# A change to a kernel

A Trainium2 kernel in raw Bass. Each change is traced through the code before it is run; then its result is given, and at the end why.

## The inputs

From the reference program:

~~~python
kernel_name = 'mk_lm_tower_d1_tok_ids256_r4_664faf'
~~~

The reference program's inputs, by name, type and shape:

~~~text
x: int32 [2, 2048]
L0_tok_emb_2: float32 [125000, 64]
L0_tok_emb_3: float32 [125000, 64]
L0_tok_emb_4: float32 [125000, 64]
L0_attn_Wk1: float32 [64, 64]
L0_attn_bk1: float32 [64]
L0_attn_Wk2: float32 [64, 64]
L0_attn_bk2: float32 [64]
L0_attn_Wq1: float32 [64, 64]
L0_attn_bq1: float32 [64]
L0_attn_Wq2: float32 [64, 64]
L0_attn_bq2: float32 [64]
L0_attn_Wv: float32 [64, 64]
L0_attn_bv: float32 [64]
L0_attn_ln_w: float32 [64]
L0_attn_ln_b: float32 [64]
L0_attn_Wo: float32 [64, 64]
L0_attn_bo: float32 [64]
L0_ffn_w1s: float32 [255, 64]
L0_ffn_b1s: float32 [255]
L0_ffn_w2s: float32 [255, 64, 64]
L0_ffn_b2s: float32 [255, 64]
~~~

## The kernel

This version passes the check below. Parts that the changes do not touch are left out, as marked.

~~~python
from contextlib import ExitStack
import concourse.bass as bass
from concourse import mybir
F32 = mybir.dt.float32
BF16 = mybir.dt.bfloat16
I32 = mybir.dt.int32
ALU = mybir.AluOpType
ACT = mybir.ActivationFunctionType
AXX = mybir.AxisListType.X
P = 128
B, T, D = 2, 2048, 64
K = 64
VOCAB = 125000
PRIME = 31
EPS = 1e-5
NT = B * T // P
TB = T // P
GT = 4
HP = GT // 2
NG = NT // GT
GN = GT * P
HN = HP * P
PAR = 64
NW = 9
GW = 32
TOKEN = 2 * D
PW = 2 * D + 2
CH = 4
NB = 3
S = P // 2
ND = PAR // 2
UNIT = 8
FU = PAR // UNIT
SU = 3
NU = FU + SU + 1
OVP = 72
OVD = OVP // 2
SLOTS = PAR * NT * P
OV0 = PAR * S
FAR = 1 << 16
BEYOND = 1 << 20
TWO_PI = 6.283185
ROUND = 12582912.0
GUESS = 1585597824.0
W01, W23, W45, W7, W6 = 0, 2, 10, 42, 106
NBLK = 170
CLS = 5 * D + GW
COLUMNS = [("ID", P), ("MASK", P), ("IOTA", P), ("FREQ", 1), ("OFF", 1), ("ANGLE", 1), ("ROUND", 1), ("EPS", NG // B * 3 * GT), ("W1", P), ("W2", P),
           ("WV", D), ("WO", D), ("HH", P), ("TREE", P), ("CLASS", P), ("B1", 1), ("B2K", 1), ("B2Q", 1), ("BNODE", 1),
           ("LNW", 1), ("LNB", 1), ("BV", D), ("BO", D), ("MEANROW", P), ("TURN", 1), ("KEEP", 1), ("LEAST", 1), ("LATER1", 1), ("LATER2", 1),
           ("SEL", 5 * P), ("TOKEN", NT), ("RANK", OVP)]
C = {}
C_ALL = 0
# ... lines 54 to 56 left out
def summed(g):
    return GT - (g * GT + GT) // TB + g * GT // TB
class Chain:
    def __init__(self, eng, sem):
        self.eng, self.sem, self.n = eng, sem, 0
    def put(self, ins):
        self.n += 1
        ins.then_inc(self.sem, 1)
    def settle(self):
        self.eng.wait_ge(self.sem, self.n)
def build(nc, x, emb2, emb3, emb4, small, nodes, paths, turns, out):
    with ExitStack() as ctx:
        def sb(name, shape, dt=F32):
            return ctx.enter_context(nc.sbuf_tensor(name, shape, dt))
        def psum(name, shape):
            return ctx.enter_context(nc.psum_tensor(name, shape, F32))
        def sem(name):
            return ctx.enter_context(nc.semaphore(name))
        def sems(names):
            return [sem(n) for n in names.split()]
        xq0 = psum("xq0", [P, 512])
        hs0 = psum("hs0", [P, 512])
# ... lines 79 to 82 left out
        cw = sb("cw", [P, C_ALL])
        def const(name, rows=P, n=None):
            return cw[0:rows, C[name]:C[name] + (n or dict(COLUMNS)[name])]
        ident, mask, iota = const("ID"), const("MASK"), const("IOTA")
# ... lines 87 to 116 left out
        xov = sb("xov", [P, OVD, PW])
# ... lines 118 to 122 left out
        bits = sb("bits", [P, HN], BF16)
        h2 = pay[:, :, D:TOKEN]
        one = sb("one", [P, NT, PAR], BF16)
        lsum = sb("lsum", [P, PAR], BF16)
        lpart = sb("lpart", [P, PAR], BF16)
        row0 = sb("row0", [P, GT])
        idx1 = sb("idx1", [P, NT], I32)
        wf = sb("wf", [P, NBLK, D])
        path = sb("path", [D + 1, PAR, GW])
        xs = pages[:, 0:ND * PW].rearrange("p (a w) -> p a w", w=PW)
        spare = pages[:, ND * PW:]
        xo = spare[:, 0:4 * PW].rearrange("p (n w) -> p n w", n=4)
        yo = spare[:, 4 * PW:4 * PW + 4 * D].rearrange("p (n d) -> p n d", n=4)
        yTs = spare[:, 1024:1024 + 2 * P]
        vq = sb("vq", [P, OVD])
        wov = sb("wov", [P, SU, UNIT, CLS])
        wlast = att[:].rearrange("p (m d) -> p m d", m=UNIT)
        plast = sb("plast", [D + 1, 2, UNIT, GW])
        x1 = feat[:].rearrange("p a b s -> p (a b s)")[:, 0:NB * 4 * P].rearrange("p (b t s) -> p b t s", b=NB, t=4)
        xb = sb("xb", [P, NB, 4, P])
# ... lines 143 to 147 left out
        zT = scratch[:].rearrange("p (b c s) -> p b c s", b=2, c=5)
        roi = sb("roi", [P, ND], I32)
        rot = sb("rot", [P, CH])
        iov = sb("iov", [P, OVD], I32)
        io4 = sb("io4", [P, 4], I32)
        onesf = sb("onesf", [P, PAR])
        cnt, oca, ocb, oce, occ, exc, cu, cv = (sb(n, [PAR, 1]) for n in ("cnt", "oca", "ocb", "oce", "occ", "exc", "cu", "cv"))
        ge1, page1 = (sb(n, [PAR, OVP]) for n in ("ge1", "page1"))
        ub, vb = (sb(n, [PAR, P]) for n in ("ub", "vb"))
        rowf = sb("rowf", [P, OVD])
        valid = sb("valid", [P, OVD])
        ovx = sb("ovx", [P, OVD], I32)
        ovq = sb("ovq", [P, 4], I32)
        pgi = sb("pgi", [1, OVP + 2], I32)
        slots = nc.dram_tensor("slots", (SLOTS, PW), F32, kind="Internal").ap()
        s_ids, s_ident, s_small, s_wf, s_slot0, s_path = sems("s_ids s_ident s_small s_wf s_slot0 s_path")
        s_xs = [sem(f"s_xs{c}") for c in range(ND // CH)]
        g_clear, dv = sems("g_clear dv")
        d_ids, p_ids, d_idx, d_fold, p_fold, d_wvt, p_wp, d_ready = sems("d_ids p_ids d_idx d_fold p_fold d_wvt p_wp d_ready")
        g_emb = [sem(f"g_emb{g}") for g in range(NG)]
        g_scat = [sem(f"g_scat{g}") for g in range(NG)]
        d_ln1, d_phase, d_mask, d_state, d_keep, d_h2, d_xf = sems("d_ln1 d_phase d_mask d_state d_keep d_h2 d_xf")
        d_bits, d_one, d_rank, d_slot, d_count = sems("d_bits d_one d_rank d_slot d_count")
        p_xT, p_q, p_hid, p_sc, p_phk, p_phq, p_inc, p_y, p_wp2 = sems("p_xT p_q p_hid p_sc p_phk p_phq p_inc p_y p_wp2")
        p_kft, p_hT, p_node, p_mis, p_rank = sems("p_kft p_hT p_node p_mis p_rank")
        a_xp, a_xT, a_hid, a_tk, a_tq, a_turn, a_sin, a_kft, a_yT, a_fT, a_pay = sems(
            "a_xp a_xT a_hid a_tk a_tq a_turn a_sin a_kft a_yT a_fT a_pay")
        p_cnt, d_ovc, p_ovi, d_cmp, p_pg, d_pg, d_ovx = sems("p_cnt d_ovc p_ovi d_cmp p_pg d_pg d_ovx")
        g_ovs, g_ovq, g_load, g_xov, g_all, d_xo, d_vq, d_iov = sems("g_ovs g_ovq g_load g_xov g_all d_xo d_vq d_iov")
        s_wov = [sem(f"s_wov{n}") for n in range(SU)]
        s_plast, s_ploop, s_wlast, s_step = sems("s_plast s_ploop s_wlast s_step")
        p_x, a_xb, a_x, p_lg, a_lg, a_act, d_g, a_g16, d_gr, a_gr16, d_gT = sems("p_x a_xb a_x p_lg a_lg a_act d_g a_g16 d_gr a_gr16 d_gT")
        p_g, d_z, p_mm, a_y, p_y2, d_y = sems("p_g d_z p_mm a_y p_y2 d_y")
        d_yo, g_out, g_ov, g_turn, g_step = sems("d_yo g_out g_ov g_turn g_step")
        def bc_mid(ap, shape):
            return ap.unsqueeze(1).to_broadcast(shape)
        def tile(t):
            return slice(t * P, (t + 1) * P)
        def columns(n, count=1):
            return slice(n * S, (n + count) * S)
        def double_rows(u, n):
            return xs[:, 4 * u + n, :] if u < FU else xov[:, 4 * (u - FU) + n, :] if u < NU - 1 else xo[:, n, :]
        def page_path(u, m, looped):
            return path[:, UNIT * u + m, :] if u < FU else wov[0:D + 1, u - FU, m, 5 * D:] if u < NU - 1 else plast[:, looped, m, :]
        def page_weights(u, m, c):
            return (wov[:, u - FU] if u < NU - 1 else wlast)[:, m, c * D:(c + 1) * D]
        def tiles(g):
            return slice(g * GT, (g + 1) * GT)
        def half(h):
            return slice(h * D, (h + 1) * D)
        ids = x.rearrange("b t -> (b t)")
        xps, qps = xq0[:, 0:HN], xq0[:, HN:2 * HN]
# ... lines 200 to 207 left out
        backps = mr[:, 0:4 * D].rearrange("p (j h d) -> p j h d", j=2, h=2)
        ovps = sc[:].rearrange("p a b -> p (a b)")
        rows_out = out.rearrange("b t d -> (b t) d")
        block = ctx.enter_context(nc.Block())
        @block.sync
        def _(sp):
            rows = ids.rearrange("(n p) -> n p", p=P)
            sp.dma_start(xi[0:NT, 3:3 + P], rows).then_inc(s_ids, 16)
            sp.dma_start(cw[:, P:C_ALL], small[:, P:C_ALL]).then_inc(s_small, 16)
            flat = slots[0:OV0].rearrange("(q a) d -> q (a d)", q=P)
            quarter = (NBLK + 3) // 4
            width, zero = OV0 // P * PW, wf[:].rearrange("p b d -> p (b d)")[:, NBLK * D - OV0 // P * PW // 2:]
            sp.wait_ge(g_clear, 1)
            for n in range(2):
                w = width // 2
                sp.wait_ge(g_emb[n], 16 * 3 * GT)
                sp.dma_start(flat[:, n * w:(n + 1) * w], zero[:, 0:w]).then_inc(s_slot0, 16)
            for n in range(4):
                b0, b1 = n * quarter, min(NBLK, (n + 1) * quarter)
                sp.wait_ge(g_emb[n + 2], 16 * 3 * GT)
                if n == 2:
                    sp.wait_ge(s_slot0, 32)
                sp.dma_start(wf[:, b0:b1, :].rearrange("p b d -> p (b d)"), nodes[:, b0 * D:b1 * D]).then_inc(s_wf, 16)
            sp.wait_ge(g_emb[6], 16 * 3 * GT)
            sp.dma_start(path[:].rearrange("p a w -> p (a w)"), paths).then_inc(s_path, 16)
            for g in range(NG):
                sp.wait_ge(g_scat[g], 16 * GT)
            first = slots[0:OV0].rearrange("(q a) d -> q a d", q=S)
            for c in range(ND // CH):
                for h in range(2):
                    sp.dma_start(xs[h * S:(h + 1) * S, c * CH:(c + 1) * CH, :],
                                 first[:, h * ND + c * CH:h * ND + (c + 1) * CH, :]).then_inc(s_xs[c], 16)
            sp.wait_ge(d_pg, 1)
            nt = sp.value_load(pgi[0:1, OVP + 1:OVP + 2], min_val=1, max_val=OVD // 4 - SU - 1)
            def classes(first):
                return [sp.value_load(pgi[0:1, bass.ds(first + m, 1)], min_val=0, max_val=PAR - 1) for m in range(UNIT)]
            def weights(c):
                return turns[bass.ds(c * P, P), 0:5 * D]
            def columns_of(c):
                return turns[bass.ds(c * P, D + 1), 5 * D:CLS]
            for u in range(SU):
                for m, c in enumerate(classes(u * UNIT)):
                    sp.dma_start(wov[:, u, m, :], turns[bass.ds(c * P, P), :]).then_inc(s_wov[u], 16)
            last = classes(SU * UNIT)
            for m, c in enumerate(last):
                sp.dma_start(plast[:, 0, m, :], columns_of(c)).then_inc(s_plast, 16)
            for m, c in enumerate(last):
                sp.dma_start(wlast[:, m, :], weights(c)).then_inc(s_wlast, 16)
            with sp.Fori(0, nt) as j:
                later = classes(j * UNIT + (SU + 1) * UNIT)
                sp.wait_ge(p_lg, j + NU)
                sp.sem_inc(s_step, 1)
                for m, c in enumerate(later):
                    sp.dma_start(plast[:, 1, m, :], columns_of(c)).then_inc(s_ploop, 16)
                sp.wait_ge(p_mm, j + NU)
                sp.sem_inc(s_step, 1)
                for m, c in enumerate(later):
                    sp.dma_start(wlast[:, m, :], weights(c)).then_inc(s_wlast, 16)
        @block.gpsimd
        def _(pool):
            pool.memset(wf[:].rearrange("p b d -> p (b d)")[:, NBLK * D - OV0 // P * PW // 2:], 0.0).then_inc(g_clear, 1)
            pool.memset(pay[:, :, TOKEN:PW], 0.0).then_inc(g_clear, 1)
            pool.memset(xov[:, NT:OVD, :], 0.0)
            def gather(g):
                for t in range(g * GT, (g + 1) * GT):
                    for j, table in enumerate((emb2, emb3, emb4)):
                        pool.indirect_dma_start(emb[:, t, j, :], None, table,
                                                bass.IndirectOffsetOnAxis(idx[:, j, t:t + 1], 0)).then_inc(g_emb[g], 16)
            def scatter(g):
                pool.wait_ge(d_slot, g + 1)
                pool.wait_ge(a_pay, g + 1)
                for t in range(g * GT, (g + 1) * GT):
                    pool.indirect_dma_start(slots, bass.IndirectOffsetOnAxis(idx1[:, t:t + 1], 0), pay[:, t, :], None,
                                            bounds_check=SLOTS - 1, oob_is_err=False).then_inc(g_scat[g], 16)
            pool.wait_ge(d_idx, 1)
            for g in range(NG):
                gather(g)
            pool.wait_ge(s_slot0, 32)
            for g in range(NG):
                scatter(g)
            pool.wait_ge(d_ovx, 1)
            for g in range(NG):
                pool.wait_ge(g_scat[g], 16 * GT)
            pool.sem_inc(g_turn, 1)
            for n in range(4 * SU):
                pool.indirect_dma_start(xov[:, n, :].bitcast(I32), None, slots.bitcast(I32), bass.IndirectOffsetOnAxis(ovx[:, n:n + 1], 0),
                                        bounds_check=SLOTS - 1, oob_is_err=False).then_inc(g_ovs, 16)
            pool.wait_ge(d_pg, 1)
            nt = pool.value_load(pgi[0:1, OVP + 1:OVP + 2], min_val=1, max_val=OVD // 4 - SU - 1)
            with pool.Fori(0, nt) as j:
                pool.tensor_copy(ovq[:], ovx[:, bass.ds(j * 4 + 4 * SU, 4)]).then_inc(g_ovq, 1)
                pool.wait_ge(g_ovq, j + 1)
                pool.sem_inc(g_step, 1)
                for n in range(4):
                    pool.indirect_dma_start(xo[:, n, :].bitcast(I32), None, slots.bitcast(I32), bass.IndirectOffsetOnAxis(ovq[:, n:n + 1], 0),
                                            bounds_check=SLOTS - 1, oob_is_err=False).then_inc(g_load, 16)
                pool.wait_ge(g_load, j * 64 + 64)
                pool.tensor_copy(xov[:, bass.ds(j * 4 + 4 * SU, 4), :], xo[:]).then_inc(g_xov, 1)
                pool.wait_ge(g_xov, j + 1)
            pool.sem_inc(g_all, 1)
            def scatter_out(index, rows):
                return pool.indirect_dma_start(rows_out, bass.IndirectOffsetOnAxis(index, 0), rows, None,
                                               bounds_check=B * T - 1, oob_is_err=False)
            for n in range(ND):
                if n % 4 == 0:
                    pool.wait_ge(d_y, n // 4 + 1)
                scatter_out(roi[:, n:n + 1], xs[:, n, D:TOKEN]).then_inc(g_out, 16)
            pool.wait_ge(d_iov, 1)
            for n in range(4 * SU):
                if n % 4 == 0:
                    pool.wait_ge(d_y, FU + n // 4 + 1)
                scatter_out(iov[:, n:n + 1], xov[:, n, D:TOKEN]).then_inc(g_out, 16)
            with pool.Fori(0, nt) as j:
                pool.wait_ge(d_yo, j + 1)
                pool.sem_inc(g_step, 1)
                for n in range(4):
                    scatter_out(io4[:, n:n + 1], yo[:, n, :]).then_inc(g_ov, 16)
                pool.wait_ge(g_ov, j * 64 + 64)
                pool.sem_inc(g_turn, 1)
            pool.wait_ge(g_out, 16 * (ND + 4 * SU))
        @block.scalar
        def _(act):
            act.dma_start(xi[1:NT, 0:3], ids.rearrange("(n p) -> n p", p=P)[0:NT - 1, P - 3:P]).then_inc(s_ids, 16)
            act.dma_start(cw[:, 0:P], small[:, 0:P]).then_inc(s_ident, 16)
            act.wait_ge(s_small, 16)
            def centre(g):
                act.wait_ge(d_ln1, g + 1)
                if g >= 2:
                    act.wait_ge(p_y, g - 1)
                for t in range(GT):
                    ins = act.activation(xp[:, g % 2, t, :], tsum[:, g % 2, t, :], ACT.Identity, bias=nbias[:, t:t + 1], scale=ry[:, t:t + 1])
                ins.then_inc(a_xp, 1)
            def turn_x(g):
                act.wait_ge(p_xT, g + 1)
                act.copy(xT[:, g % 2, :], xps).then_inc(a_xT, 1)
            def hidden(g):
                act.wait_ge(p_hid, g + 1)
                act.activation(hid[:].rearrange("q (a h s) -> q h a s", h=2, s=P), mm[:, :, 0:HN].rearrange("q h (a s) -> q h a s", s=P),
                               ACT.Gelu, bias=const("B1")).then_inc(a_hid, 1)
            def phases(g):
                act.wait_ge(p_phq, g + 1)
                act.activation(ph[:, 1, :], mm[:, 0, :], ACT.Tanh, bias=const("B2Q")).then_inc(a_tq, 1)
                act.wait_ge(p_phk, g + 1)
                act.activation(ph[:, 0, :], mm[:, 1, :], ACT.Tanh, bias=const("B2K")).then_inc(a_tk, 1)
                act.wait_ge(a_tk, g + 1)
                act.wait_ge(a_tq, g + 1)
                act.activation(pu[:].bitcast(I32), ph[:], ACT.Identity, bias=const("OFF"), scale=const("FREQ")).then_inc(a_turn, 1)
            def features(g):
                act.wait_ge(d_phase, g + 1)
                if g >= 2:
                    act.wait_ge(p_y, g - 1)
                act.activation(feat[:, g % 2], pr[:], ACT.Sin, bias=const("ANGLE"), scale=TWO_PI).then_inc(a_sin, 1)
            def turn_k(g):
                act.wait_ge(p_kft, g + 1)
                if g:
                    act.wait_ge(p_inc, g)
                act.copy(kft[:], mm[:, 1, :].rearrange("p (t f) -> p t f", t=GT)).then_inc(a_kft, 1)
            def turn_y(g):
                act.wait_ge(p_y, g + 1)
                if g:
                    act.wait_ge(p_wp2, g)
                act.copy(yT[:], yps).then_inc(a_yT, 1)
            def turn_f(g):
                act.wait_ge(p_hT, g + 1)
                if g:
                    act.wait_ge(p_node, g)
                act.copy(fT[:], hps).then_inc(a_fT, 1)
            def payload(g):
                act.wait_ge(d_xf, g + 1)
                act.wait_ge(g_clear, 2)
                act.copy(pay[:, tiles(g), 0:D], xfin[:]).then_inc(a_pay, 1)
            for k in range(NG + 3):
# ... lines 380 to 394 left out
            def turn_pages(u, j=0):
                act.wait_ge(p_x, j + (u + 1))
                if u >= NB:
                    act.wait_ge(d_z, j * 4 + 4 * (u - NB + 1))
                    act.wait_ge(p_lg, j + (u - NB + 1))
                xT4 = (tp1 if u == 1 else tp)[0:D, :].rearrange("p (a b) -> p a b", a=4)
                act.copy(xb[0:D, u % NB], xT4).then_inc(a_xb, 1)
                return xT4
            def left_half(u, xT4):
                act.copy(x1[0:D, u % NB], xT4)
            def right_half(u, xT4):
                act.copy(x1[D:P, u % NB], xT4).then_inc(a_x, 1)
            def both_halves(u, xT4):
                left_half(u, xT4)
                right_half(u, xT4)
            def gates(u, j=0):
                lg = lgps1 if u == 1 else lgps
                act.wait_ge(p_lg, j + (u + 1))
                if u:
                    act.wait_ge(d_g, j + u)
                act.activation(la[:], lg[:, 0:P], ACT.Abs)
                act.activation(s6[:], lg[:, P:2 * P], ACT.Identity, bias=const("KEEP"), scale=const("TURN")).then_inc(a_lg, 1)
                act.wait_ge(a_lg, j + (u + 1))
                act.activation(ge[:], la[:], ACT.Gelu).then_inc(a_act, 1)
            def split(u, j=0):
                act.wait_ge(d_g, j + (u + 1))
                act.copy(g16[:], g32[:]).then_inc(a_g16, 1)
            def split_rest(u, j=0):
                act.wait_ge(d_gr, j + (u + 1))
                if u:
                    act.wait_ge(d_gT, j + u)
                act.copy(gr16[:], gr32[:]).then_inc(a_gr16, 1)
            def results(u, j=0):
                act.wait_ge(p_mm, j + (u + 1))
                if u:
                    act.wait_ge(p_y2, j + u)
                act.copy(yTs[:], zps).then_inc(a_y, 1)
# ... lines 432 to 462 left out
        def _(pe):
# ... lines 464 to 491 left out
            def ranks(g):
# ... lines 493 to 500 left out
                if g:
                    pe.matmul(rankps, ones64[:], bc_mid(lsum[:], [P, GT, PAR]), start=False, stop=False)
                pe.matmul(rankps, onesb[0:1, :], iotab[:].rearrange("p t c -> p (t c)"), start=False, stop=True).then_inc(p_rank, 1)
            def turn_x(g):
                pe.wait_ge(a_xp, g + 1)
                if g:
                    pe.wait_ge(a_xT, g)
                    pe.wait_ge(d_keep, g)
                for p in range(HP):
                    last = pe.transpose(xps[:, tile(p)], xp[:, g % 2, 2 * p:2 * p + 2, :].rearrange("q t d -> q (t d)"), ident)
                last.then_inc(p_xT, 1)
# ... lines 512 to 531 left out
            def base(g):
                for p in range(HP):
                    last = pe.matmul(qps[:, tile(p)], xT[:, g % 2, tile(p)], wqd[:], start=True, stop=True)
                last.then_inc(p_q, 1)
            def turn_h(g):
                pe.wait_ge(d_xf, g + 1)
                if g:
                    pe.wait_ge(a_fT, g)
                    pe.wait_ge(d_bits, g)
                for p in range(HP):
                    last = pe.transpose(hps[:, tile(p)], xfin[:, 2 * p:2 * p + 2, :].rearrange("q t d -> q (t d)"), ident)
                last.then_inc(p_hT, 1)
# ... lines 544 to 554 left out
            def phases(g):
                pe.wait_ge(a_hid, g + 1)
                pe.matmul(mm[:, 0, :], cw[D:P, C["W2"]:C["W2"] + P], hid[D:P, :], start=True, stop=True).then_inc(p_phq, 1)
                pe.matmul(mm[:, 1, :], const("W2", D), hid[0:D, :], start=True, stop=True).then_inc(p_phk, 1)
            def node_scores(g):
                pe.wait_ge(a_fT, g + 1)
                pe.matmul(nodeps, const("TREE"), fT[:], start=True, stop=True).then_inc(p_node, 1)
            def project(g):
                pe.wait_ge(a_yT, g + 1)
                if g:
                    pe.wait_ge(d_h2, g)
                for p in range(HP):
                    last = pe.matmul(yp[:, 1, p * 2 * P:(p + 1) * 2 * P], yT[:, tile(p)], wpd[:], start=True, stop=True)
                last.then_inc(p_wp2, 1)
            def classes(g):
                pe.wait_ge(d_bits, g + 1)
                if g:
                    pe.wait_ge(d_rank, g)
                for p in range(HP):
                    last = pe.matmul(misps[:, tile(p)], bits[:, tile(p)], claw[:], start=True, stop=True)
                last.then_inc(p_mis, 1)
            def keep_busy(count, bank=mm[:, 0, :]):
                for _ in range(count):
                    pe.matmul(bank, tri64[:], sel[:, 0, 0:4, :].rearrange("p c s -> p (c s)"), start=True, stop=True)
# ... lines 579 to 601 left out
            pe.wait_ge(d_count, NG)
            pe.matmul(sc[0:PAR, 1, 0:1], lsum[:], onesb[:, 0:1], start=True, stop=True).then_inc(p_cnt, 1)
            keep_busy(3)
            pe.wait_ge(d_ovc, 1)
            pe.matmul(sc[0:PAR, 1, 1:2], cw[0:PAR, C["MASK"]:C["MASK"] + PAR], oce[:], start=True, stop=True).then_inc(p_ovi, 1)
            keep_busy(6)
            pe.wait_ge(d_cmp, 1)
            pe.matmul(ovps[0:1, 3 * P + OVP:3 * P + OVP + 1], onesf[0:PAR, 0:1], oce[:], start=True, stop=True)
            pe.matmul(ovps[0:1, 3 * P:3 * P + OVP], cw[0:PAR, C["TOKEN"]:C["TOKEN"] + 1], page1[:], start=True, stop=True)
            pe.matmul(ovps[:, 2 * P:2 * P + OVP], ub[:], page1[:], start=True, stop=True)
            pe.matmul(ovps[:, 0:OVP], vb[:], page1[:], start=True, stop=True).then_inc(p_pg, 1)
            def turn_pages(u, j=0):
                if u >= 2:
                    pe.wait_ge(a_x, j + u)
                if u < FU:
                    pe.wait_ge(s_xs[4 * u // CH], 32)
                elif u < NU - 1:
                    pe.wait_ge(g_ovs, 64 * SU)
                else:
                    pe.wait_ge(d_xo, j + 1)
                    pe.matmul(tp[:, 0:D], ones64[:], tri64[:, 0:D], start=True, stop=True)
                for n in range(4):
                    last = pe.transpose((tp1 if u == 1 else tp)[0:D, tile(n)], double_rows(u, n)[:, 0:D], ident)
                last.then_inc(p_x, 1)
            def node_logits(u, j=0, looped=0):
                lg = lgps1 if u == 1 else lgps
                pe.wait_ge(a_xb, j + (u + 1))
                if u >= 2:
                    pe.wait_ge(a_lg, j + u)
                if FU <= u < NU - 1:
                    pe.wait_ge(s_wov[u - FU], 16 * UNIT)
                elif looped:
                    pe.wait_ge(s_ploop, j * (16 * UNIT))
                elif u == NU - 1:
                    pe.wait_ge(s_plast, 16 * UNIT)
                for s in range(2):
                    for n in range(4):
                        rows = slice(n * GW, (n + 1) * GW)
                        pe.matmul(lg[rows, columns(s)], page_path(u, 2 * n + s, looped), xb[0:D + 1, u % NB, n, columns(s)],
                                  start=True, stop=True, tile_position=(0, n * GW))
                for s in range(2):
                    for n in range(4):
                        rows = slice(n * GW, (n + 1) * GW)
                        last = pe.matmul(lg[rows, columns(2 + s)], page_path(u, 2 * n + s, looped)[:, NW - 1:NW].to_broadcast([D + 1, GW]),
                                         xb[0:D + 1, u % NB, n, columns(s)], start=True, stop=True, tile_position=(0, n * GW))
                last.then_inc(p_lg, 1)
            def spread(u, n, j=0):
                pe.wait_ge(d_gT, j + (u + 1))
                if 4 * u + n > 1:
                    pe.wait_ge(d_z, j * 4 + (4 * u + n - 1))
                for c in range(5):
                    last = pe.matmul(gps[n % 2][:, tile(c)], sel[:, n, c, :], gT[:, u % NB, :], start=True, stop=True)
                last.then_inc(p_g, 1)
            def node_products(u, part, j=0):
# ... lines 656 to 659 left out
                z, last = zT[:, u % 2], None
                def product(h, c, weights, first, count, stop):
                    rows = P if c < 4 else D + NW
                    return pe.matmul(zps[half(h), columns(first - 4 * h, count)], weights[0:rows], z[0:rows, c, columns(first, count)],
                                     start=(c == 0), stop=stop)
# ... lines 665 to 675 left out
                else:
                    if u == NU - 1:
                        pe.wait_ge(s_wlast, j * (16 * UNIT) + 16 * UNIT)
                    for c in range(5):
                        for h in range(2):
# ... lines 681 to 693 left out
            pe.wait_ge(s_path, 16)
            pe.wait_ge(d_pg, 1)
            for u in range(2):
                turn_pages(u)
# ... lines 698 to 717 left out
            with pe.Fori(0, nt) as j:
# ... lines 719 to 724 left out
                for n in range(4):
                    spread(u, n, j + 1)
                pe.wait_ge(s_wlast, j * (16 * UNIT) + 2 * 16 * UNIT)
                pe.matmul(tp[:, 0:D], ones64[:], tri64[:, 0:D], start=True, stop=True)
        @block.vector
        def _(dve):
# ... lines 731 to 764 left out
            settle()
            dve.tensor_scalar(lnb64[:], lnb64[:], 1.0 / D, None, ALU.mult).then_inc(d_fold, 1)
            put(dve.tensor_copy(hcat[:, 0:D], const("HH", D, D)))
            put(dve.tensor_tensor(rtmp[:].rearrange("p a b -> p (a b)")[:, 0:P], mask, ident, ALU.subtract))
# ... lines 769 to 787 left out
            put(dve.tensor_copy(wpd[D:P, P:2 * P], yp[D:P, 1, 0:P]))
            dve.wait_ge(g_clear, 2)
            put(dve.tensor_copy(pay[:, :, TOKEN], const("TOKEN")))
            settle()
            dve.wait_ge(d_wvt, 1)
            dve.sem_inc(d_ready, 1)
            def embed(g):
                t0, par = g * GT, g % 2
                dve.wait_ge(g_emb[g], 16 * 3 * GT)
                if g >= 2:
                    dve.wait_ge(a_xp, g - 1)
# ... lines 799 to 805 left out
            def reduce_phase(g):
                dve.wait_ge(a_turn, g + 1)
                if g:
                    dve.wait_ge(a_sin, g)
                dve.scalar_tensor_tensor(out=pr[:], in0=ph[:], scalar=const("FREQ"), in1=pu[:].bitcast(I32), op0=ALU.mult,
                                         op1=ALU.subtract).then_inc(d_phase, 1)
# ... lines 812 to 826 left out
            def statistics(n, src):
                for t in range(0, GT, 2):
                    put(dve.bn_stats(bn[:, n * GT + t:n * GT + t + 2, :].rearrange("p t k -> p (t k)"),
                                     src[:, t:t + 2, :].rearrange("p t d -> p d t")))
            def layernorms(a, r, f):
# ... lines 832 to 841 left out
                if a >= 1:
                    dve.wait_ge(a_xp, min(a, NG))
                put(dve.tensor_scalar(y.bitcast(I32), v.bitcast(I32), -0.5, GUESS, ALU.mult, ALU.add))
                settle()
# ... lines 846 to 863 left out
                if 0 <= f < NG:
# ... lines 865 to 870 left out
                    settle()
                    dve.tensor_tensor(xfin[:, 0:n, :], xfin[:, 0:n, :], ry[:, c:c + n].unsqueeze(2).to_broadcast([P, n, D]), ALU.mult).then_inc(d_xf, 1)
                if 0 <= r < NG:
                    for t in range(GT):
# ... lines 875 to 881 left out
            def causal(g):
                dve.wait_ge(p_sc, g + 1)
                if g:
                    dve.wait_ge(p_y, g)
                dve.tensor_tensor(pt[:], sc[:], bc_mid(mask, [P, GT, P]), ALU.mult).then_inc(d_mask, 1)
            def keep(g):
                dve.wait_ge(p_q, g + 1)
                dve.scalar_tensor_tensor(out=h2[:, tiles(g), :], in0=tsum[:, g % 2], scalar=0.25, in1=qps.rearrange("p (t d) -> p t d", t=GT),
                                         op0=ALU.mult, op1=ALU.add).then_inc(d_keep, 1)
# ... lines 891 to 902 left out
            def choices(g):
                dve.wait_ge(p_node, g + 1)
                if g:
                    dve.wait_ge(p_mis, g)
                dve.tensor_scalar(bits[:], nodeps, const("BNODE"), 0.0, ALU.add, ALU.is_gt).then_inc(d_bits, 1)
            def member(g):
                dve.wait_ge(p_mis, g + 1)
                dve.tensor_single_scalar(one[:, tiles(g), :].rearrange("p t c -> p (t c)"), misps, 0.0, op=ALU.is_equal).then_inc(d_one, 1)
            for k in range(NG + 4):
# ... lines 912 to 931 left out
                if 0 <= k - 4 < NG:
                    place(k - 4)
            dve.wait_ge(p_cnt, 1)
            put(dve.tensor_copy(onesb[:], ident))
            put(dve.tensor_copy(cnt[:], sc[0:PAR, 1, 0:1]))
# ... lines 937 to 939 left out
            settle()
            dve.tensor_scalar(oce[:], ocb[:], -ROUND, 0.0, ALU.add, ALU.max).then_inc(d_ovc, 1)
            dve.wait_ge(p_ovi, 1)
            put(dve.tensor_copy(occ[:], sc[0:PAR, 1, 1:2]))
            dve.wait_ge(d_ovc, 1)
            put(dve.tensor_tensor(exc[:], sc[0:PAR, 1, 1:2], oce[:], ALU.subtract))
            settle()
            put(dve.tensor_scalar(ge1[:], iota[0:PAR, 0:OVP], exc[:], None, ALU.is_ge))
            put(dve.scalar_tensor_tensor(out=cu[:], in0=exc[:], scalar=-float(OV0), in1=cw[0:PAR, C["TOKEN"]:C["TOKEN"] + 1],
                                         op0=ALU.mult, op1=ALU.add))
            put(dve.scalar_tensor_tensor(out=cv[:], in0=exc[:], scalar=float(S), in1=cnt[:], op0=ALU.mult, op1=ALU.add))
            settle()
            put(dve.scalar_tensor_tensor(out=page1[:], in0=iota[0:PAR, 0:OVP], scalar=occ[:], in1=ge1[:],
                                         op0=ALU.is_lt, op1=ALU.mult))
            put(dve.tensor_scalar(ub[:], iota[0:PAR, :], 0.0, cu[:], ALU.mult, ALU.add))
            put(dve.tensor_scalar(vb[:], iota[0:PAR, :], 0.0, cv[:], ALU.mult, ALU.add))
            settle()
            dve.memset(ovx[:], BEYOND).then_inc(d_cmp, 1)
            dve.wait_ge(p_pg, 1)
            dve.wait_ge(d_cmp, 1)
            rank1 = const("RANK")
            for h in range(2):
                rows = half(h)
                mine = lambda ap: ap[rows, h:h + OVP - 1:2]
                put(dve.tensor_tensor(valid[rows], mine(ovps[:, 0:OVP]), mine(rank1), ALU.is_ge))
                put(dve.scalar_tensor_tensor(out=rowf[rows], in0=mine(rank1), scalar=float(PAR), in1=mine(ovps[:, 2 * P:2 * P + OVP]),
                                             op0=ALU.mult, op1=ALU.add))
            put(dve.tensor_scalar(pgi[0:1, 0:OVP], ovps[0:1, 3 * P:3 * P + OVP], -1.0, 0.0, ALU.add, ALU.max))
            put(dve.tensor_scalar(pgi[0:1, OVP:OVP + 1], ovps[0:1, 3 * P + OVP:3 * P + OVP + 1], float(UNIT - 1 - SU * UNIT), float(UNIT),
                                  ALU.add, ALU.max))
            settle()
            put(dve.scalar_tensor_tensor(out=rowf[:], in0=valid[:], scalar=-float(BEYOND), in1=rowf[:],
                                         op0=ALU.mult, op1=ALU.add))
            dve.tensor_single_scalar(pgi[0:1, OVP + 1:OVP + 2], pgi[0:1, OVP:OVP + 1], 3, op=ALU.logical_shift_right).then_inc(d_pg, 1)
            settle()
            dve.tensor_scalar(ovx[:], rowf[:], float(BEYOND - PAR - 1), None, ALU.add).then_inc(d_ovx, 1)
            def products(u, n, j=0):
                dve.wait_ge(p_g, j * 4 + (4 * u + n + 1))
                dve.wait_ge(a_x, j + (u + 1))
                if n == 0 and u >= 2:
                    dve.wait_ge(p_mm, j + (u - 1))
                z, w = zT[:, u % 2, :, tile(n)], gps[n % 2][:, 0:5 * P].rearrange("p (c s) -> p c s", c=5)
                dve.tensor_tensor(z[:, 0:4, :], w[:, 0:4, :], bc_mid(x1[:, u % NB, n, :], [P, 4, P]), ALU.mult)
                dve.tensor_tensor(z[:, 4, :], w[:, 4, :], xb[:, u % NB, n, :], ALU.mult).then_inc(d_z, 1)
            def tokens(c):
                dve.wait_ge(s_xs[c], 32)
                src = xs[:, c * CH:(c + 1) * CH, TOKEN]
                settle()
                put(dve.tensor_scalar(rot[:], src, 0.0, float(FAR + 1), ALU.is_equal, ALU.mult))
                settle()
                put(dve.scalar_tensor_tensor(out=roi[:, c * CH:(c + 1) * CH], in0=src, scalar=-1.0, in1=rot[:], op0=ALU.add, op1=ALU.add))
            def finish(u, j=0):
                dve.wait_ge(p_y2, j + (u + 1))
                by_half = lambda rows: rows.rearrange("p (h i) d -> p h i d", h=2)
                back = backps.rearrange("p i h d -> p h i d")
                if u == NU - 1:
                    dve.tensor_tensor(by_half(yo[:]), by_half(xov[:, bass.ds(j * 4 + 4 * SU, 4), D:TOKEN]), back, ALU.add).then_inc(d_yo, 1)
                else:
                    h = by_half((xs if u < FU else xov)[:, 4 * (u % FU):4 * (u % FU) + 4, D:TOKEN])
                    dve.tensor_tensor(h, h, back, ALU.add).then_inc(d_y, 1)
            def gates(u, j=0):
                dve.wait_ge(a_act, j + (u + 2))
                if u:
                    dve.wait_ge(a_g16, j + u)
                dve.scalar_tensor_tensor(out=g32[:], in0=s6[:], scalar=const("LEAST"), in1=ge[:], op0=ALU.is_gt,
                                         op1=ALU.mult).then_inc(d_g, 1)
            def gates_rest(u, j=0):
                dve.wait_ge(a_g16, j + (u + 1))
                if u:
                    dve.wait_ge(a_gr16, j + u)
                dve.scalar_tensor_tensor(out=gr32[:], in0=g16[:], scalar=const("LATER1"), in1=g32[:], op0=ALU.mult,
                                         op1=ALU.add).then_inc(d_gr, 1)
            def gates_last(u, j=0):
                dve.wait_ge(a_gr16, j + (u + 1))
                if u >= NB:
                    dve.wait_ge(p_g, j * 4 + 4 * (u - NB + 1))
                dve.scalar_tensor_tensor(out=gT[:, u % NB, :], in0=gr16[:], scalar=const("LATER2"), in1=gr32[:], op0=ALU.mult,
                                         op1=ALU.add).then_inc(d_gT, 1)
# ... lines 1018 to 1021 left out
            for n in range(4 * NU):
# ... lines 1023 to 1027 left out
                    (gates, gates_rest, gates_last)[n](1)
                if n % 4 == 0 and 2 <= u + 1 < NU:
                    gates_rest(u + 1)
                if n % 4 == 1 and 2 <= u + 1 < NU:
                    gates_last(u + 1)
                if n % 4 == 1 and u >= 2:
                    finish(u - 2)
                if n % 4 == 3 and u + 2 < NU:
                    gates(u + 2)
                if n == 18:
                    dve.wait_ge(g_all, 1)
                    dve.wait_ge(g_ovs, 64 * SU)
                    dve.tensor_copy(xo[:], xov[:, 4 * SU:4 * SU + 4, :]).then_inc(d_xo, 1)
                    dve.scalar_tensor_tensor(out=vq[:], in0=xov[:, :, TOKEN], scalar=-float(FAR + 1), in1=valid[:],
                                             op0=ALU.add, op1=ALU.mult).then_inc(d_vq, 1)
                    dve.wait_ge(d_vq, 1)
                    dve.tensor_scalar(iov[:], vq[:], float(FAR), None, ALU.add).then_inc(d_iov, 1)
            finish(NU - 2)
            dve.wait_ge(d_iov, 1)
            nt = dve.value_load(pgi[0:1, OVP + 1:OVP + 2], min_val=1, max_val=OVD // 4 - SU - 1)
            with dve.Fori(0, nt) as j:
                u = NU - 1
                dve.wait_ge(p_x, j + NU)
                dve.tensor_copy(xo[:], xov[:, bass.ds(j * 4 + 4 * SU + 4, 4), :]).then_inc(d_xo, 1)
                dve.wait_ge(g_turn, j + 1)
                dve.tensor_copy(io4[:], iov[:, bass.ds(j * 4 + 4 * SU, 4)])
                finish(u, j)
                dve.wait_ge(p_g, j * 4 + 4 * NU)
                gates(u, j + 1)
                gates_rest(u, j + 1)
                gates_last(u, j + 1)
                for n in range(4):
                    products(u, n, j + 1)
def CLASS_OF(np):
    k = np.arange(PAR)
    return 2 * (k % ND) + k // ND
def lay_out_small(np, w):
    a = np.zeros((P, C_ALL), np.float32)
    r = np.arange(P)
    a[:, C["ID"]:C["ID"] + P] = r[:, None] == r[None]
    a[:, C["MASK"]:C["MASK"] + P] = r[:, None] <= r[None]
    a[:, C["IOTA"]:C["IOTA"] + P] = r[None]
    a[:, C["FREQ"]] = 2.0 ** (r % K // 16) / 2
    a[:, C["ROUND"]] = ROUND
# ... lines 1072 to 1074 left out
    eps[:, :, 0], eps[:, :, 2] = 16 * EPS, EPS
    eps[:, :, 1] = EPS * K * (1 + r[:, None, None] + P * np.arange(TB).reshape(TB // GT, GT))
    a[:, C["EPS"]:C["EPS"] + 3 * TB] = eps.reshape(P, 3 * TB)
    sel = a[:, C["SEL"]:C["SEL"] + 5 * P].reshape(P, 5, P)
# ... lines 1079 to 1097 left out
        half = slice(n * D, (n + 1) * D)
# ... lines 1099 to 1120 left out
    for c0, upper, count in ((W01, 0, 2), (W23, 2, 8), (W45, 4, 32)):
# ... lines 1122 to 1134 left out
def lay_out_paths(np, w1s, b1s):
    a = np.zeros((D + 1, PAR, GW), np.float32)
    p = np.arange(PAR)
    nodes = [(1 << level) - 1 + (p >> (6 - level)) for level in range(6)] + [127 + 2 * p, 128 + 2 * p, 63 + p]
    for part in range(3):
        for n, node in enumerate(nodes):
            a[:D, :, part * NW + n] = w1s[node].T
            a[D, :, part * NW + n] = b1s[node]
    return a.reshape(D + 1, PAR * GW)
def lay_out_turns(np, nodes, paths):
    nodes, paths = nodes.reshape(P, NBLK, D), paths.reshape(D + 1, PAR, GW)
    p = CLASS_OF(np)
    a = np.zeros((PAR, P, CLS), np.float32)
    for c, blk in enumerate((W01 + (p >> 5), W23 + (p >> 3), W45 + (p >> 1), W7 + p, W6 + p)):
        a[:, :, c * D:(c + 1) * D] = nodes[:, blk].transpose(1, 0, 2)
    a[:, :D + 1, 5 * D:] = paths[:, p].transpose(1, 0, 2)
    return a.reshape(PAR * P, CLS)
def kernel(**inputs):
# ... lines 1153 to 1165 left out
    args = [nc.dram_tensor(n, a.shape, mybir.dt.from_np(a.dtype), kind="ExternalInput").ap() for n, a in arrays.items()]
    out = nc.dram_tensor("out", (B, T, D), F32, kind="ExternalOutput").ap()
# ... lines 1168 to 1170 left out
~~~

## The check

Each version is built for the chip and then run in the instruction-level simulator with its race detector on. The run must end, and the outputs must be finite and agree with the reference within bounds. A version can fail by a data race, a semaphore race, a deadlock, NaN or inf, wrong values, a read of memory that it has not written, or a refusal by the build. The simulator fills memory that was never written with NaN and refuses most reads of bytes that still belong to an earlier tile.

## Change 1, to the kernel above

~~~diff
--- before.py
+++ after.py
@@ -38,7 +38,6 @@
 SLOTS = PAR * NT * P
 OV0 = PAR * S
 FAR = 1 << 16
-BEYOND = 1 << 20
 TWO_PI = 6.283185
 ROUND = 12582912.0
 GUESS = 1585597824.0
@@ -154,11 +153,11 @@
         cnt, oca, ocb, oce, occ, exc, cu, cv = (sb(n, [PAR, 1]) for n in ("cnt", "oca", "ocb", "oce", "occ", "exc", "cu", "cv"))
         ge1, page1 = (sb(n, [PAR, OVP]) for n in ("ge1", "page1"))
         ub, vb = (sb(n, [PAR, P]) for n in ("ub", "vb"))
-        rowf = sb("rowf", [P, OVD])
+        rowf = sb("rowf", [1, OVP])
         valid = sb("valid", [P, OVD])
-        ovx = sb("ovx", [P, OVD], I32)
-        ovq = sb("ovq", [P, 4], I32)
+        held = sb("held", [P, OVD], I32)
         pgi = sb("pgi", [1, OVP + 2], I32)
+        pgs = sb("pgs", [1, OVP], I32)
         slots = nc.dram_tensor("slots", (SLOTS, PW), F32, kind="Internal").ap()
         s_ids, s_ident, s_small, s_wf, s_slot0, s_path = sems("s_ids s_ident s_small s_wf s_slot0 s_path")
         s_xs = [sem(f"s_xs{c}") for c in range(ND // CH)]
@@ -172,8 +171,9 @@
         p_kft, p_hT, p_node, p_mis, p_rank = sems("p_kft p_hT p_node p_mis p_rank")
         a_xp, a_xT, a_hid, a_tk, a_tq, a_turn, a_sin, a_kft, a_yT, a_fT, a_pay = sems(
             "a_xp a_xT a_hid a_tk a_tq a_turn a_sin a_kft a_yT a_fT a_pay")
-        p_cnt, d_ovc, p_ovi, d_cmp, p_pg, d_pg, d_ovx = sems("p_cnt d_ovc p_ovi d_cmp p_pg d_pg d_ovx")
-        g_ovs, g_ovq, g_load, g_xov, g_all, d_xo, d_vq, d_iov = sems("g_ovs g_ovq g_load g_xov g_all d_xo d_vq d_iov")
+        p_cnt, d_ovc, p_ovi, d_cmp, p_pg, d_pg, d_rows = sems("p_cnt d_ovc p_ovi d_cmp p_pg d_pg d_rows")
+        s_turn, s_every, d_xo, d_iov = sems("s_turn s_every d_xo d_iov")
+        s_more = [sem(f"s_more{n}") for n in range(SU)]
         s_wov = [sem(f"s_wov{n}") for n in range(SU)]
         s_plast, s_ploop, s_wlast, s_step = sems("s_plast s_ploop s_wlast s_step")
         p_x, a_xb, a_x, p_lg, a_lg, a_act, d_g, a_g16, d_gr, a_gr16, d_gT = sems("p_x a_xb a_x p_lg a_lg a_act d_g a_g16 d_gr a_gr16 d_gT")
@@ -239,8 +239,24 @@
                                  first[:, h * ND + c * CH:h * ND + (c + 1) * CH, :]).then_inc(s_xs[c], 16)
             sp.wait_ge(d_pg, 1)
             nt = sp.value_load(pgi[0:1, OVP + 1:OVP + 2], min_val=1, max_val=OVD // 4 - SU - 1)
+            def starts(first):
+                return nc.values_load_multi_w_load_instructions(pgs[0:1, bass.ds(first, UNIT)], [mybir.EngineType.SP], min_val=0,
+                                                                max_val=SLOTS - OV0 + PAR - 1)[1]
+            def page_rows(start):
+                return slots[bass.ds(start, S, step=PAR), :]
+            for u in range(SU):
+                for m, start in enumerate(starts(u * UNIT)):
+                    sp.dma_start(xov[half(m % 2), 4 * u + m // 2, :], page_rows(start)).then_inc(s_more[u], 16)
+            with sp.Fori(0, nt) as j:
+                for m, start in enumerate(starts(j * UNIT + SU * UNIT)):
+                    sp.dma_start(xov[half(m % 2), bass.ds(j * 4 + (4 * SU + m // 2), 1), :],
+                                 page_rows(start).unsqueeze(1)).then_inc(s_turn, 16)
+                sp.wait_ge(s_turn, j * (16 * UNIT) + 16 * UNIT)
+                sp.sem_inc(s_step, 1)
+            sp.sem_inc(s_every, 1)
             def classes(first):
-                return [sp.value_load(pgi[0:1, bass.ds(first + m, 1)], min_val=0, max_val=PAR - 1) for m in range(UNIT)]
+                return nc.values_load_multi_w_load_instructions(pgi[0:1, bass.ds(first, UNIT)], [mybir.EngineType.SP], min_val=0,
+                                                                max_val=PAR - 1)[1]
             def weights(c):
                 return turns[bass.ds(c * P, P), 0:5 * D]
             def columns_of(c):
@@ -285,26 +301,11 @@
             pool.wait_ge(s_slot0, 32)
             for g in range(NG):
                 scatter(g)
-            pool.wait_ge(d_ovx, 1)
             for g in range(NG):
                 pool.wait_ge(g_scat[g], 16 * GT)
             pool.sem_inc(g_turn, 1)
-            for n in range(4 * SU):
-                pool.indirect_dma_start(xov[:, n, :].bitcast(I32), None, slots.bitcast(I32), bass.IndirectOffsetOnAxis(ovx[:, n:n + 1], 0),
-                                        bounds_check=SLOTS - 1, oob_is_err=False).then_inc(g_ovs, 16)
             pool.wait_ge(d_pg, 1)
             nt = pool.value_load(pgi[0:1, OVP + 1:OVP + 2], min_val=1, max_val=OVD // 4 - SU - 1)
-            with pool.Fori(0, nt) as j:
-                pool.tensor_copy(ovq[:], ovx[:, bass.ds(j * 4 + 4 * SU, 4)]).then_inc(g_ovq, 1)
-                pool.wait_ge(g_ovq, j + 1)
-                pool.sem_inc(g_step, 1)
-                for n in range(4):
-                    pool.indirect_dma_start(xo[:, n, :].bitcast(I32), None, slots.bitcast(I32), bass.IndirectOffsetOnAxis(ovq[:, n:n + 1], 0),
-                                            bounds_check=SLOTS - 1, oob_is_err=False).then_inc(g_load, 16)
-                pool.wait_ge(g_load, j * 64 + 64)
-                pool.tensor_copy(xov[:, bass.ds(j * 4 + 4 * SU, 4), :], xo[:]).then_inc(g_xov, 1)
-                pool.wait_ge(g_xov, j + 1)
-            pool.sem_inc(g_all, 1)
             def scatter_out(index, rows):
                 return pool.indirect_dma_start(rows_out, bass.IndirectOffsetOnAxis(index, 0), rows, None,
                                                bounds_check=B * T - 1, oob_is_err=False)
@@ -616,7 +617,7 @@
                 if u < FU:
                     pe.wait_ge(s_xs[4 * u // CH], 32)
                 elif u < NU - 1:
-                    pe.wait_ge(g_ovs, 64 * SU)
+                    pe.wait_ge(d_rows, u - FU + 1)
                 else:
                     pe.wait_ge(d_xo, j + 1)
                     pe.matmul(tp[:, 0:D], ones64[:], tri64[:, 0:D], start=True, stop=True)
@@ -954,25 +955,23 @@
             put(dve.tensor_scalar(ub[:], iota[0:PAR, :], 0.0, cu[:], ALU.mult, ALU.add))
             put(dve.tensor_scalar(vb[:], iota[0:PAR, :], 0.0, cv[:], ALU.mult, ALU.add))
             settle()
-            dve.memset(ovx[:], BEYOND).then_inc(d_cmp, 1)
+            dve.sem_inc(d_cmp, 1)
             dve.wait_ge(p_pg, 1)
-            dve.wait_ge(d_cmp, 1)
             rank1 = const("RANK")
+            put(dve.scalar_tensor_tensor(out=rowf[:], in0=rank1[0:1], scalar=float(PAR), in1=ovps[0:1, 2 * P:2 * P + OVP],
+                                         op0=ALU.mult, op1=ALU.add))
+            put(dve.tensor_scalar(pgi[0:1, 0:OVP], ovps[0:1, 3 * P:3 * P + OVP], -1.0, 0.0, ALU.add, ALU.max))
+            put(dve.tensor_scalar(pgi[0:1, OVP:OVP + 1], ovps[0:1, 3 * P + OVP:3 * P + OVP + 1], float(UNIT - 1 - SU * UNIT), float(UNIT),
+                                  ALU.add, ALU.max))
+            settle()
+            put(dve.tensor_scalar(pgs[:], rowf[:], -float(PAR + 1), float(SLOTS - OV0 + PAR - 1), ALU.add, ALU.min))
             for h in range(2):
                 rows = half(h)
                 mine = lambda ap: ap[rows, h:h + OVP - 1:2]
                 put(dve.tensor_tensor(valid[rows], mine(ovps[:, 0:OVP]), mine(rank1), ALU.is_ge))
-                put(dve.scalar_tensor_tensor(out=rowf[rows], in0=mine(rank1), scalar=float(PAR), in1=mine(ovps[:, 2 * P:2 * P + OVP]),
-                                             op0=ALU.mult, op1=ALU.add))
-            put(dve.tensor_scalar(pgi[0:1, 0:OVP], ovps[0:1, 3 * P:3 * P + OVP], -1.0, 0.0, ALU.add, ALU.max))
-            put(dve.tensor_scalar(pgi[0:1, OVP:OVP + 1], ovps[0:1, 3 * P + OVP:3 * P + OVP + 1], float(UNIT - 1 - SU * UNIT), float(UNIT),
-                                  ALU.add, ALU.max))
-            settle()
-            put(dve.scalar_tensor_tensor(out=rowf[:], in0=valid[:], scalar=-float(BEYOND), in1=rowf[:],
-                                         op0=ALU.mult, op1=ALU.add))
+            settle()
             dve.tensor_single_scalar(pgi[0:1, OVP + 1:OVP + 2], pgi[0:1, OVP:OVP + 1], 3, op=ALU.logical_shift_right).then_inc(d_pg, 1)
-            settle()
-            dve.tensor_scalar(ovx[:], rowf[:], float(BEYOND - PAR - 1), None, ALU.add).then_inc(d_ovx, 1)
+            put(dve.tensor_scalar(held[:], valid[:], -1.0, None, ALU.mult))
             def products(u, n, j=0):
                 dve.wait_ge(p_g, j * 4 + (4 * u + n + 1))
                 dve.wait_ge(a_x, j + (u + 1))
@@ -988,6 +987,10 @@
                 put(dve.tensor_scalar(rot[:], src, 0.0, float(FAR + 1), ALU.is_equal, ALU.mult))
                 settle()
                 put(dve.scalar_tensor_tensor(out=roi[:, c * CH:(c + 1) * CH], in0=src, scalar=-1.0, in1=rot[:], op0=ALU.add, op1=ALU.add))
+            def tokens_alone(rows, doubles):
+                count = 4
+                return dve.tensor_tensor(rows.bitcast(I32), xov[:, doubles, :].bitcast(I32),
+                                         held[:, doubles].unsqueeze(2).to_broadcast([P, count, PW]), ALU.bitwise_and)
             def finish(u, j=0):
                 dve.wait_ge(p_y2, j + (u + 1))
                 by_half = lambda rows: rows.rearrange("p (h i) d -> p h i d", h=2)
@@ -1034,13 +1037,16 @@
                     finish(u - 2)
                 if n % 4 == 3 and u + 2 < NU:
                     gates(u + 2)
+                if n in (14, 16, 18):
+                    dve.wait_ge(s_more[n // 2 - 7], 16 * UNIT)
+                    tokens_alone(xov[:, 2 * n - 28:2 * n - 24, :], slice(2 * n - 28, 2 * n - 24)).then_inc(d_rows, 1)
                 if n == 18:
-                    dve.wait_ge(g_all, 1)
-                    dve.wait_ge(g_ovs, 64 * SU)
-                    dve.tensor_copy(xo[:], xov[:, 4 * SU:4 * SU + 4, :]).then_inc(d_xo, 1)
-                    dve.scalar_tensor_tensor(out=vq[:], in0=xov[:, :, TOKEN], scalar=-float(FAR + 1), in1=valid[:],
-                                             op0=ALU.add, op1=ALU.mult).then_inc(d_vq, 1)
-                    dve.wait_ge(d_vq, 1)
+                    dve.wait_ge(s_every, 1)
+                    tokens_alone(xo[:], slice(4 * SU, 4 * SU + 4)).then_inc(d_xo, 1)
+                    put(dve.tensor_tensor(vq[:].bitcast(I32), xov[:, :, TOKEN].bitcast(I32), held[:], ALU.bitwise_and))
+                    settle()
+                    put(dve.scalar_tensor_tensor(out=vq[:], in0=vq[:], scalar=-float(FAR + 1), in1=valid[:], op0=ALU.add, op1=ALU.mult))
+                    settle()
                     dve.tensor_scalar(iov[:], vq[:], float(FAR), None, ALU.add).then_inc(d_iov, 1)
             finish(NU - 2)
             dve.wait_ge(d_iov, 1)
@@ -1048,7 +1054,7 @@
             with dve.Fori(0, nt) as j:
                 u = NU - 1
                 dve.wait_ge(p_x, j + NU)
-                dve.tensor_copy(xo[:], xov[:, bass.ds(j * 4 + 4 * SU + 4, 4), :]).then_inc(d_xo, 1)
+                tokens_alone(xo[:], bass.ds(j * 4 + 4 * SU + 4, 4)).then_inc(d_xo, 1)
                 dve.wait_ge(g_turn, j + 1)
                 dve.tensor_copy(io4[:], iov[:, bass.ds(j * 4 + 4 * SU, 4)])
                 finish(u, j)
~~~

### Trace

1. Hunks in order.
 - `BEYOND` goes.
 - `rowf` becomes [1, 72]; `ovx` and `ovq` go; `held` [P, 36] I32 and `pgs` [1, 72] I32 come.
 - `g_ovs g_ovq g_load g_xov g_all d_vq d_ovx` go; `d_rows s_turn s_every s_more[0..2]` come.
 - SP gains strided page loads from `slots` into `xov`, static and looped; `classes` uses a multi-load.
 - Pool loses its indirect gathers and its copy loop.
 - PE waits `d_rows` in place of `g_ovs`.
 - DVE computes `pgs` and `held`, masks `xov` in place at n = 14, 16, 18, masks `xo`, and forms `vq` by AND and then arithmetic. The DVE loop masks into `xo`.

2. Page start values. SLOTS = 64·32·128 = 262144, OV0 = 4096. `rowf = rank1[0]·64 + cu`, then minus 65. With `cu = -4096·exc + (k+1)` and row 0's rank taken as 64·(page+1)+1, page 0 of class 0 gives 65·64 + 1 − 65 = 4096, slot rank 64 of class 0. Row i adds 64·i, which `bass.ds(start, S, step=PAR)` gives. `lay_out_small` is partly left out, so the rank constant is inferred from the removed index formula, with which this agrees. An empty page has sum 0 and gives 4096·(page+1) − 1. The minimum caps it at 258111, whose last row is 258111 + 4032 = 262143, inside `slots`. No fault.

3. Are `pgs` and `nt` ready for SP? `pgs` is a `put`, `settle()` follows the two `valid` puts, and only then does the shift increment `d_pg`. SP waits `d_pg`. `rowf` is settled before `pgs` reads it. `dve.sem_inc(d_cmp, 1)` is a sequencer action, but the preceding `settle()` has waited for `page1`, `ub` and `vb`. PE's later matmuls are therefore ordered.

4. Index ranges. The maximum nt is 36//4 − 3 − 1 = 5. In the SP loop, j = 0 reads `pgs` 24..31 and fills doubles 12..15; j = 2 reads 40..47 and fills 20..23; j = 4 reads 56..63 and fills 28..31. The DVE look-ahead at j = 4 reads doubles 32..35 of `xov` and `held`, which exist. `s_turn` reaches 128 per trip and is waited for as such. `s_every` follows the last wait, so it covers all looped loads.

5. Does SP overwrite `xov` while a scatter still uses related memory? SP waits for every `g_scat[g]` before it issues `xs` and the pages. The allocation lines near `pay` are left out, but that wait covers a possible alias. The Pool memset of doubles 32..35 has no increment, and the Pool copies behind it are gone. SP never writes those doubles, though DVE reads them; the Pool DMAs behind the memset supply `g_scat`. No increment covers this memset any longer, and this is not taken as the finding.

6. Deadlock? DVE at n = 14 waits `s_more[0] >= 128`; eight loads of 16 supply it. n = 16 and 18 are alike. SP needs only `d_pg` and the scatters, both earlier. PE's waits for u = 8, 9, 10 are `d_rows` 1, 2, 3, increments made at u = 3 and 4 of the DVE loop. The PE order is partly left out, but nothing printed makes DVE at n = 18 depend on page 8. No cycle shows.

7. The masks. `held = valid · −1` gives −1 or 0 in I32. `tokens_alone` has shapes [P, 4, 130] and a broadcast [P, 4, 1]. AND on the VectorE in raw-bit mode is exact, per the Trainium skill on scalar operands and raw-bit mode. `held` is a `put` with no direct settle; `tokens` has one, but its call lines are left out, so that is open.

8. NaN question. Only rows that hold tokens are written beyond OV0; the zero fill covers `slots[0:OV0]`. The old gather skipped invalid rows. The new `page_rows` reads whole pages, so invalid rows bring NaN into `xov` as F32, without the bitcast that the old gathers had. AND clears them in `xo`, in doubles 0..11 and in `vq`. The looped `finish` still reads raw `xov[:, bass.ds(j * 4 + 4 * SU, 4), D:TOKEN]`, so `yo` has NaN in invalid rows. Their index is `FAR` = 65536, above B·T − 1, so those rows never reach `out`. This is a possible NaN on the way, depending on whether intermediate values are tested.

9. Same-engine order at n = 18. DVE runs:
 `tokens_alone(xov[:, 8:12, :], slice(8, 12)).then_inc(d_rows, 1)`
 `dve.wait_ge(s_every, 1)`
 `tokens_alone(xo[:], slice(12, 16)).then_inc(d_xo, 1)`
 `put(dve.tensor_tensor(vq[:].bitcast(I32), xov[:, :, TOKEN].bitcast(I32), held[:], ALU.bitwise_and))`
 The last reads column TOKEN = 128 of all 36 doubles, including 8..11, which the first instruction wrote. Does a wait stand between? `s_every` is incremented by SP after its loads, with no relation to `d_rows`. The first write increments `d_rows`, not `dv`, so even a `settle()` would not cover it. DVE nowhere waits for `d_rows`.

10. Could program order close it? The VectorE page of the Trainium skill says that the drain does not make a same-engine read-after-write safe and that a semaphore is what orders it. It also measures that one intervening DVE op removes the staleness, and the `xo` mask is such an op. That is a measurement of timing, not a semaphore order. Values would agree either way, because AND with the same mask twice changes nothing; a detector of unordered accesses does not weigh values. The kernel's other dependent DVE pairs carry a wait: `settle()` after `rot`, `settle()` before `iov`, and `wait_ge(d_ovc, 1)` before reading `oce`. The new pair has none.

11. The earlier masks. Doubles 0..3 (n = 14) and 4..7 (n = 16) are read by the same `vq` instruction. One indirect order would run through PE: pages 8 and 9 turned, and their effect waited for by DVE, before n = 18. DVE is then at u = 4, and gates only run to u + 2. For doubles 8..11 no such path can exist, as PE's third wait is met only by the n = 18 increment itself.

12. Later readers of the masked rows are ordered. `finish(8)` waits `p_y2`, which follows PE's read behind `d_rows`. `vq` to `vq` and `vq` to `iov` are settled. The looped `xo` write waits `p_x`.

13. Weighing. The `xov` write by the third mask and the `vq` read have no semaphore between them on any schedule, so a data race is the leading forecast. The NaN rows arriving through F32 loads are second and could be met earlier if intermediate values are tested. Wrong values and a hang look unlikely.

Verdict before the run: it fails with a data race (chance of passing: 24 in 100).

### Result

The version produced NaN or inf.

~~~text
NonfiniteError: slots has 7670 nan elements, 92.1875%
~~~

## Trying a fix

Step 8 found it: 64 rows of 130 are 8320 elements, and 7670 are 59 unwritten rows, read as F32 by `page_rows`. Both DMA sides need the removed `bitcast(I32)`; the looped `finish` needs masked rows. Steps 9, 7 and 5 name three unordered accesses, also ordered here.

~~~diff
--- before.py
+++ after.py
@@ -244,11 +244,11 @@
                                                                 max_val=SLOTS - OV0 + PAR - 1)[1]
             def page_rows(start):
-                return slots[bass.ds(start, S, step=PAR), :]
+                return slots.bitcast(I32)[bass.ds(start, S, step=PAR), :]
             for u in range(SU):
                 for m, start in enumerate(starts(u * UNIT)):
-                    sp.dma_start(xov[half(m % 2), 4 * u + m // 2, :], page_rows(start)).then_inc(s_more[u], 16)
+                    sp.dma_start(xov[half(m % 2), 4 * u + m // 2, :].bitcast(I32), page_rows(start)).then_inc(s_more[u], 16)
             with sp.Fori(0, nt) as j:
                 for m, start in enumerate(starts(j * UNIT + SU * UNIT)):
-                    sp.dma_start(xov[half(m % 2), bass.ds(j * 4 + (4 * SU + m // 2), 1), :],
+                    sp.dma_start(xov[half(m % 2), bass.ds(j * 4 + (4 * SU + m // 2), 1), :].bitcast(I32),
                                  page_rows(start).unsqueeze(1)).then_inc(s_turn, 16)
                 sp.wait_ge(s_turn, j * (16 * UNIT) + 16 * UNIT)
@@ -284,5 +284,5 @@
             pool.memset(wf[:].rearrange("p b d -> p (b d)")[:, NBLK * D - OV0 // P * PW // 2:], 0.0).then_inc(g_clear, 1)
             pool.memset(pay[:, :, TOKEN:PW], 0.0).then_inc(g_clear, 1)
-            pool.memset(xov[:, NT:OVD, :], 0.0)
+            pool.memset(xov[:, NT:OVD, :], 0.0).then_inc(g_clear, 1)
             def gather(g):
                 for t in range(g * GT, (g + 1) * GT):
@@ -989,5 +989,5 @@
                 put(dve.scalar_tensor_tensor(out=roi[:, c * CH:(c + 1) * CH], in0=src, scalar=-1.0, in1=rot[:], op0=ALU.add, op1=ALU.add))
             def tokens_alone(rows, doubles):
-                count = 4
+                count = rows.shape[1]
                 return dve.tensor_tensor(rows.bitcast(I32), xov[:, doubles, :].bitcast(I32),
                                          held[:, doubles].unsqueeze(2).to_broadcast([P, count, PW]), ALU.bitwise_and)
@@ -1039,8 +1039,13 @@
                     gates(u + 2)
                 if n in (14, 16, 18):
+                    settle()
                     dve.wait_ge(s_more[n // 2 - 7], 16 * UNIT)
                     tokens_alone(xov[:, 2 * n - 28:2 * n - 24, :], slice(2 * n - 28, 2 * n - 24)).then_inc(d_rows, 1)
                 if n == 18:
                     dve.wait_ge(s_every, 1)
+                    dve.wait_ge(g_clear, 3)
+                    dve.wait_ge(d_rows, 3)
+                    put(tokens_alone(xov[:, 4 * SU:OVD, :], slice(4 * SU, OVD)))
+                    settle()
                     tokens_alone(xo[:], slice(4 * SU, 4 * SU + 4)).then_inc(d_xo, 1)
                     put(dve.tensor_tensor(vq[:].bitcast(I32), xov[:, :, TOKEN].bitcast(I32), held[:], ALU.bitwise_and))
~~~

The page loads move raw words, as the old gathers did, and every double is masked before an F32 read, the looped `finish` included. The waits on `d_rows`, `g_clear` and `dv` order the mask pairs and the last memset. The mask over doubles 12 to 35 touches ones no page fills; they are likely written earlier through `pay`, since the old `vq` read their token column. A refusal of the dynamic bitcasts, or a hidden order elsewhere, remains the main risk. Chance of passing: 70 in 100.

The patched version read memory that it had not written, or went out of bounds.

~~~text
RuntimeError: Attempt to read data for DRAM tensor slots accessed memory that's partially uninitialized
~~~

### A second try, on top of the first

The first patch fell short. Its bitcast removed the message about NaN, but the simulator now says directly that the DMA reads unwritten bytes of `slots`. No later mask can help, since the read itself is refused. Only `slots[0:OV0]` is zero-filled; beyond it, `scatter` writes one row per token. The old gathers skipped rows without a token, while `page_rows` takes 64 rows of every page, partly filled or empty. This repair writes those rows before the scatters. SP now waits for `d_pg`, copies zeros from double `NT` of `xov` into all 72 pages, and Pool scatters only after that. Pages without tokens start at 4096·(page+1) − 1 or at 258111, so they can share rows with others; each fill is therefore waited for before the next.

~~~diff
--- before.py
+++ after.py
@@ -175,4 +175,5 @@
         s_turn, s_every, d_xo, d_iov = sems("s_turn s_every d_xo d_iov")
         s_more = [sem(f"s_more{n}") for n in range(SU)]
+        s_fill = sem("s_fill")
         s_wov = [sem(f"s_wov{n}") for n in range(SU)]
         s_plast, s_ploop, s_wlast, s_step = sems("s_plast s_ploop s_wlast s_step")
@@ -231,4 +232,16 @@
             sp.wait_ge(g_emb[6], 16 * 3 * GT)
             sp.dma_start(path[:].rearrange("p a w -> p (a w)"), paths).then_inc(s_path, 16)
+            def starts(first):
+                return nc.values_load_multi_w_load_instructions(pgs[0:1, bass.ds(first, UNIT)], [mybir.EngineType.SP], min_val=0,
+                                                                max_val=SLOTS - OV0 + PAR - 1)[1]
+            def page_rows(start):
+                return slots.bitcast(I32)[bass.ds(start, S, step=PAR), :]
+            sp.wait_ge(g_clear, 3)
+            sp.wait_ge(d_pg, 1)
+            with sp.Fori(0, OVP // UNIT) as j:
+                for m, start in enumerate(starts(j * UNIT)):
+                    sp.dma_start(page_rows(start), xov[0:S, NT, :].bitcast(I32)).then_inc(s_fill, 16)
+                    sp.wait_ge(s_fill, j * (16 * UNIT) + 16 * (m + 1))
+                    sp.sem_inc(s_step, 1)
             for g in range(NG):
                 sp.wait_ge(g_scat[g], 16 * GT)
@@ -240,9 +253,4 @@
             sp.wait_ge(d_pg, 1)
             nt = sp.value_load(pgi[0:1, OVP + 1:OVP + 2], min_val=1, max_val=OVD // 4 - SU - 1)
-            def starts(first):
-                return nc.values_load_multi_w_load_instructions(pgs[0:1, bass.ds(first, UNIT)], [mybir.EngineType.SP], min_val=0,
-                                                                max_val=SLOTS - OV0 + PAR - 1)[1]
-            def page_rows(start):
-                return slots.bitcast(I32)[bass.ds(start, S, step=PAR), :]
             for u in range(SU):
                 for m, start in enumerate(starts(u * UNIT)):
@@ -300,4 +308,5 @@
                 gather(g)
             pool.wait_ge(s_slot0, 32)
+            pool.wait_ge(s_fill, 16 * OVP)
             for g in range(NG):
                 scatter(g)
~~~

Every row that a page load can name is written before the scatters, so the reads should be accepted; the scatters then put the tokens over the zeros. Nothing printed on the way to `d_pg` waits for a scatter, so no cycle shows, but left-out lines could hold one. Other risks are a constant loop bound, `s_fill` reaching 1152, more registers on SP, and an order between DRAM writes that the detector does not accept. The masks have not yet been run. Chance of passing: 60 in 100.

The patched version passed the check.

The run confirms that the loads read written rows and that the masks hold in the simulator; nothing ran on a chip. The patch cures the fault, but `scatter` now waits for `d_pg` and 72 fills in series. By the code the zeros change no output, since unused rows are masked or dropped; the fill is there to meet the check's rule on reads. "Both DMA sides need the removed `bitcast(I32)`" is not borne out: alone it cured nothing. "Steps 9, 7 and 5 name three unordered accesses" says too much: step 7 left its case open, and step 5 did not take its own as a finding. That `pay` wrote doubles 12 to 31 was a guess at left-out lines. The added waits were not tested alone.

## Why change 1 failed

Under this check, a load that takes whole blocks needs every row of them written first. The check refuses this read of unwritten memory, and the two runs show that for `slots` the element type only chooses the message: F32 reports NaN, I32 reports missing data.

Before the change, `BEYOND` pushed unused rows past `SLOTS - 1`, so the bounds check skipped them; that skip kept the gathers from reading unwritten rows. No run shows what their bitcast added.

On a chip (not run) this read alone should do no harm by the code: `held` clears unused rows before PE, and unmasked rows in the looped `finish` carry index `FAR`, which the output scatter drops.

The trace in hindsight. Step 8 reached the right rows: "`page_rows` reads whole pages, so invalid rows bring NaN into `xov` as F32". It then followed the NaN to `yo` and made the failure depend on "whether intermediate values are tested". Step 13 ranked it second.

The failing access is the load itself, before any mask. DVE waits `s_every`, which follows all page loads, before the `vq` read, so the load precedes the race.

Step 2 closed with "No fault" after testing the page starts and that addresses stay inside `slots`, not that the rows were written.

The missing wait of steps 9 to 11 was not reached in the run of change 1. The patched version has `dve.wait_ge(d_rows, 3)` before the `vq` read, and `dve.wait_ge(g_clear, 3)` where step 5 had set aside the missing order behind the Pool memset of doubles 32..35. No run shows whether either gap would have been flagged.

To carry over. When a gather that skips unused rows becomes a plain load of whole blocks, list who wrote every row of the block before the load. Neither a mask applied afterwards nor another element type helps under a checker that tests whether the load's source was written.
